# A change to a kernel

A Trainium2 kernel in Tile. Each change is traced through the code before it is run; then its result is given, and at the end why.

## The inputs

The reference program's inputs, by name, type and shape:

~~~text
L0_attn_a_x: float32 [8, 512, 256]
L0_attn_a_W_q: float32 [256, 256]
L0_attn_a_W_k: float32 [256, 256]
L0_attn_a_W_v: float32 [256, 256]
L0_attn_b_q_w: float32 [16, 64, 256]
L0_attn_b_q_b: float32 [16, 1, 64]
L0_attn_b_k_w: float32 [16, 64, 256]
L0_attn_b_k_b: float32 [16, 1, 64]
L0_attn_b_v_w: float32 [16, 64, 256]
L0_attn_b_v_b: float32 [16, 1, 64]
L0_attn_b_l_w: float32 [256, 1024]
L0_attn_b_l_b: float32 [1, 256]
L0_ffn_W_r: float32 [256, 256]
L0_ffn_W_k: float32 [256, 256]
L0_ffn_W_v: float32 [256, 256]
L0_ffn_mu_r: float32 [256]
L0_ffn_mu_k: float32 [256]
~~~

## The kernel

This version passes the check below.

~~~python
from contextlib import ExitStack
import concourse.bass as bass
import concourse.tile as tile
from concourse import mybir
from concourse._compat import with_exitstack
from concourse.masks import make_identity
F32 = mybir.dt.float32
AF = mybir.ActivationFunctionType
ALU = mybir.AluOpType
AX = mybir.AxisListType
P = 128
B, S, D = 8, 512, 256
H, HD = 16, 64
NT = S // P
KC = D // P
NP = H // 2
HS = S // 2
LN_EPS = 1e-5
NORM_EPS = 1e-12
BANK = 1.72
FFN = 1.1 + 6 * BANK
FAST = BANK / 2
BANKS = 4
X_LANDS = 12.0
PASS = {"T": 0.3, "A": 0.1, "V": 0.1, "G": 0.1}
class Steps:
    def __init__(self, gen, due, lead):
        self.gen, self.due, self.rank = gen, due, due - lead
        self.advance(None)
    def advance(self, end):
        try:
            step = self.gen.send(end)
        except StopIteration:
            self.live = False
            return
        self.live = True
        self.on, self.cost, self.ready = step[:3]
        self.gate = step[3] if len(step) > 3 else -1
        self.mark = step[4] if len(step) > 4 else None
class Order:
    def __init__(self):
        self.free = {"T": 0.0, "A": 0.0, "V": 0.0, "G": 0.0}
        self.chains, self.period, self.spent = [], -1, 0.0
        self.marks = {None: 0.0}
        self.banks, self.current = [], None
    @property
    def now(self):
        return self.free["T"]
    def add(self, gen, due, lead=0):
        self.chains.append(Steps(gen, due, lead))
    def place(self, on, us, ready):
        self.free[on] = max(self.free[on], ready) + us
        return self.free[on] + PASS[on]
    def take(self):
        while not self.vacant():
            self.run(self.banks[-BANKS])
        self.banks.append(self.current)
    def give(self):
        self.banks = [None if c is self.current else c for c in self.banks]
    def vacant(self):
        return len(self.banks) < BANKS or self.banks[-BANKS] is None
    def start(self, c):
        return max(c.ready, self.free[c.on], self.marks[c.mark])
    def run(self, c):
        if c.on == "T":
            self.spent += c.cost
        end = self.place(c.on, c.cost, max(c.ready, self.marks[c.mark]))
        outer, self.current = self.current, c
        c.advance(end)
        self.current = outer
        if not c.live:
            self.chains.remove(c)
    def able(self, most=99.0):
        return [
            c for c in self.chains
            if c.mark in self.marks and c.gate <= self.period
            and (c.on != "T" or c.cost <= most and self.vacant())
        ]
    def first(self, a):
        c = min(a, key=self.start)
        same = [d for d in a if d.on == c.on and self.start(d) <= self.start(c) + 0.4]
        return min(same, key=lambda d: (d not in self.banks, d.rank))
    def fill(self, budget=0.0, slack=1.0):
        begin = self.spent
        late = {"V": slack, "A": slack, "G": slack + 2.0}
        while True:
            a = [
                c for c in self.able(2 * (budget - (self.spent - begin)))
                if (self.start(c) <= self.now + 0.2 if c.on == "T"
                    else self.start(c) + c.cost <= self.now + late[c.on])
            ]
            if not a:
                return
            self.run(self.first(a))
    def until(self, period):
        while any(c.due <= period for c in self.chains):
            self.run(self.first(self.able()))
    def finish(self):
        self.period = 10**6
        while self.chains:
            self.run(self.first(self.able()))
@with_exitstack
def kernel_body(ctx: ExitStack, tc: tile.TileContext, a: dict, out: bass.AP):
    nc = tc.nc
    const = ctx.enter_context(tc.tile_pool(name="const", bufs=1))
    res = ctx.enter_context(tc.tile_pool(name="res", bufs=4))
    one = ctx.enter_context(tc.tile_pool(name="one", bufs=1))
    two = ctx.enter_context(tc.tile_pool(name="two", bufs=2))
    small = ctx.enter_context(tc.tile_pool(name="small", bufs=8))
    epool = ctx.enter_context(tc.tile_pool(name="epool", bufs=6))
    cpool = ctx.enter_context(tc.tile_pool(name="cpool", bufs=6))
    heads = ctx.enter_context(tc.tile_pool(name="heads", bufs=3))
    parts = ctx.enter_context(tc.tile_pool(name="parts", bufs=2))
    ps_sc = ctx.enter_context(tc.tile_pool(name="ps_sc", bufs=2, space=bass.MemoryType.PSUM))
    ps_mm = ctx.enter_context(tc.tile_pool(name="ps_mm", bufs=BANKS, space=bass.MemoryType.PSUM))
    ctx.enter_context(tc.manual_schedule())
    order = Order()
    x, asked = {}, {}
    def load_x(b, queues=None):
        x[b] = res.tile([P, NT, D], F32, tag="x", name=f"x_{b}")
        asked[b] = order.now
        rows = a["x"][b].rearrange("(t p) d -> p t d", p=P)
        if queues is None:
            nc.sync.dma_start(out=x[b], in_=rows)
        else:
            for t in range(NT):
                queues[t % len(queues)].dma_start(out=x[b][:, t, :], in_=rows[:, t, :])
            asked[b] -= X_LANDS
    def weight(name, shape, queue):
        t = const.tile(shape, F32, tag=name, name=name)
        queue.dma_start(out=t, in_=a[name])
        return t
    load_x(0, [nc.sync, nc.scalar])
    wkv = const.tile([P, KC, 2 * D], F32, tag="wkv", name="wkv")
    for kc in range(KC):
        (nc.sync, nc.scalar)[kc].dma_start(out=wkv[:, kc, :], in_=a["wkv"][:, kc, :])
    load_x(1)
    wq = weight("wq", [P, KC, D], nc.scalar)
    mu = weight("mu", [P, 2, KC], nc.gpsimd)
    fk = weight("fk", [P, KC, D], nc.sync)
    fr = weight("fr", [P, KC, D], nc.scalar)
    fv = weight("fv", [P, KC, D], nc.sync)
    ident = const.tile([P, P], F32, tag="ident", name="ident")
    make_identity(nc, ident)
    neg_half = const.tile([P, 4], F32, tag="neg_half", name="neg_half")
    nc.gpsimd.memset(neg_half, -0.5)
    mean_s = const.tile([P, P], F32, tag="mean_s", name="mean_s")
    nc.gpsimd.memset(mean_s, 1.0 / S)
    bias = const.tile([P, 2, NP], F32, tag="bias", name="bias")
    nc.gpsimd.dma_start(out=bias[:, 0, :], in_=a["qb"])
    nc.gpsimd.dma_start(out=bias[:, 1, :], in_=a["kb"])
    aq = weight("aq", [P, KC, H * HD], nc.sync)
    ak = weight("ak", [P, KC, H * HD], nc.scalar)
    av = weight("av", [P, KC, H * HD], nc.sync)
    vb = const.tile([P, H * HD], F32, tag="vb", name="vb")
    lb = const.tile([P, 1, D], F32, tag="lb", name="lb")
    dbias = const.tile([P, 2, NP // 2], F32, tag="dbias", name="dbias")
    dvb = const.tile([P, 2, 2 * P], F32, tag="dvb", name="dvb")
    nc.gpsimd.dma_start(out=vb, in_=a["vb"].partition_broadcast(P))
    nc.gpsimd.dma_start(out=lb[:, 0, :], in_=a["lb"].partition_broadcast(P))
    def bank(name):
        order.take()
        return ps_mm.tile([P, 512], F32, tag="mm", name=name)
    sets = {}
    def buffers(own):
        if own not in sets:
            s = {
                n: one.tile([P, 2, 512], F32, tag=f"{n}{own}", name=f"{n}{own}")
                for n in ("xn", "xr", "xk")
            }
            s["ka"], s["r"] = s["xn"], s["xk"]
            s["xp"] = one.tile([P, 2, KC, HS + 1], F32, tag=f"xp{own}", name=f"xp{own}")
            nc.gpsimd.memset(s["xp"][:, 0, :, 0:1], 0.0)
            sets[own] = s
        return sets[own]
    def chunks(t, h):
        return t[:, h, :].rearrange("p (k s) -> p k s", k=KC)
    def tiles(t, h):
        return t[:, h, :].rearrange("p (t d) -> p t d", t=2)
    def normed_t(src, name, s, h, dst, ready, gate=-1):
        ready = yield "V", 1.15, ready
        mv = small.tile([P, 2, 2], F32, tag="mv", name=f"mv_{name}_{h}")
        for u in range(2):
            st = small.tile([P, 6], F32, tag="st", name=f"st_{name}_{h}_{u}")
            nc.vector.bn_stats(st, src[:, 2 * h + u, :])
            nc.vector.bn_aggr(mv[:, u, :], st)
        ready = yield "G", 0.95, ready
        rstd = small.tile([P, 2], F32, tag="rstd", name=f"rstd_{name}_{h}")
        nc.gpsimd.tensor_scalar(rstd, mv[:, :, 1], LN_EPS, 1.0, ALU.add, ALU.mult)
        nc.gpsimd.tensor_tensor(rstd, rstd, neg_half[:, :2], ALU.pow)
        ready = yield "V", 0.72, ready
        xn = tiles(s["xn"], h)
        for u in range(2):
            nc.vector.tensor_scalar(
                xn[:, u, :], src[:, 2 * h + u, :], mv[:, u, 0:1], rstd[:, u : u + 1],
                ALU.subtract, ALU.mult,
            )
        ready = yield "T", 0.55, ready, gate
        ps = bank(f"tr_{name}_{h}").rearrange("p (k s) -> p k s", k=KC)
        for kc in range(KC):
            for u in range(2):
                nc.tensor.transpose(
                    ps[:, kc, u * P : (u + 1) * P], xn[:, u, kc * P : (kc + 1) * P], ident
                )
        ready = yield "A", 0.65, ready
        to = dst()
        if h == 0 and to is None:
            nc.scalar.copy(s["xp"][:, 1, :, 0:1], ps[:, :, HS - 1 : HS])
        if to is None:
            to = s["xp"][:, h, :, 1:]
        nc.scalar.copy(to, ps)
        order.give()
        order.marks[name, h] = ready
        return ready
    def rows(name, lhs, rhs):
        ps = bank(name)
        n = len(lhs)
        for u in range(2):
            for i in range(n):
                nc.tensor.matmul(
                    ps[:, u * D : (u + 1) * D],
                    lhsT=lhs[i][:, u * P : (u + 1) * P],
                    rhs=rhs[i],
                    start=(i == 0),
                    stop=(i == n - 1),
                )
        return ps
    def chunks_of(w):
        return [w[:, kc, :] for kc in range(KC)]
    def half_of(xb, h):
        return xb[:, 2 * h : 2 * h + 2, :].rearrange("p t d -> p (t d)")
    def ffn(xb, name, s, h, ready, add_on):
        ready = yield from normed_t(xb, name, s, h, lambda: None, ready)
        ready = yield "G", 1.05, ready, -1, (name, 0)
        xp = s["xp"][:, h]
        xr, xk = chunks(s["xr"], h), chunks(s["xk"], h)
        nc.gpsimd.tensor_tensor(xr, xp[:, :, 1:], xp[:, :, :HS], ALU.subtract)
        for i, dst in ((1, xk), (0, xr)):
            ready = yield "V", 0.84, ready
            for kc in range(KC):
                nc.vector.scalar_tensor_tensor(
                    dst[:, kc, :], xr[:, kc, :], mu[:, i, kc : kc + 1], xp[:, kc, :HS],
                    ALU.mult, ALU.add,
                )
            if i == 1:
                mixed = ready
        done = yield "T", BANK, mixed
        ps = bank(f"k_{name}_{h}")
        for dc in range(KC):
            for kc in range(KC):
                nc.tensor.matmul(
                    ps[:, dc * HS : (dc + 1) * HS], lhsT=fk[:, kc, dc * P : (dc + 1) * P],
                    rhs=xk[:, kc, :], start=(kc == 0), stop=(kc == KC - 1),
                )
        done = yield "A", 0.6, done
        ka, r = s["ka"][:, h, :], s["r"][:, h, :]
        nc.scalar.activation(ka, ps, AF.Relu)
        squared = yield "V", 0.7, done
        nc.vector.scalar_tensor_tensor(ka, ps, 0.5, ka, ALU.mult, ALU.mult)
        order.give()
        ready = yield "T", BANK, ready
        ps = rows(f"r_{name}_{h}", chunks_of(xr), chunks_of(fr))
        yield "A", 0.6, ready
        nc.scalar.activation(r, ps, AF.Tanh, scale=0.5)
        order.give()
        ready = yield "T", BANK, squared
        ps = rows(f"o_{name}_{h}", chunks_of(chunks(s["ka"], h)), chunks_of(fv))
        ready = yield "V", 0.7, ready
        nc.vector.scalar_tensor_tensor(r, r, 1.0, ps, ALU.add, ALU.mult)
        order.give()
        return (yield from add_to(xb, h, r, ready, add_on))
    def add_to(xb, h, r, ready, add_on):
        ready = yield *(("V", 0.7) if add_on is nc.vector else ("G", 1.3)), ready
        xt = half_of(xb, h)
        add_on.tensor_tensor(xt, xt, r, ALU.add)
        return ready
    xta, vh, fronts = {}, {}, set()
    halves, means = {}, {}
    def both(key):
        halves[key] = halves.get(key, 0) + 1
        return halves[key] == 2
    def add_front(b):
        if b < B and (b < 2 or b - 1 in fronts) and b in x:
            for h in range(2):
                order.add(linear(b, h), *due_of(b))
    def due_of(b):
        return (-1 if b == 0 else NP * b - 4), NP
    def adder(b):
        return nc.vector if b < 2 else nc.gpsimd
    def power(dst, src, b, h, i, ready):
        ready = yield "G", 0.95, ready
        nc.gpsimd.tensor_scalar(dst, src, NORM_EPS**2, 1.0, ALU.max, ALU.mult)
        nc.gpsimd.tensor_tensor(dst, dst, neg_half[:, :2], ALU.pow)
        return ready
    def linear(b, h):
        xb, s = x[b], buffers(b == 1)
        ready = yield from normed_t(
            xb, f"a{b}", s, h, lambda: s["xp"][:, h, :, 1:], asked[b] + X_LANDS
        )
        xt, kv = s["xp"][:, h, :, 1:], tiles(s["ka"], h)
        ss = small.tile([P, 2], F32, tag="ss", name=f"ssk_{b}_{h}")
        arrived = ready
        for u in range(2):
            ready = yield "T", BANK, arrived
            ps = bank(f"kv_{b}_{h}_{u}")
            for kc in range(KC):
                nc.tensor.matmul(
                    ps, lhsT=xt[:, kc, u * P : (u + 1) * P], rhs=wkv[:, kc, :],
                    start=(kc == 0), stop=(kc == KC - 1),
                )
            ready = yield "A", 0.96, ready
            vs = two.tile([P, D], F32, tag="av", name=f"av_{b}_{h}_{u}")
            nc.scalar.copy(vs, ps[:, D:])
            sq = one.tile([P, D], F32, tag="sq", name=f"sqk_{b}_{h}_{u}")
            nc.scalar.activation(sq, ps[:, :D], AF.Square, accum_out=ss[:, u : u + 1])
            if u == 1:
                order.add(queries(b, h), *due_of(b))
            ready = yield "V", 0.42, ready
            nc.vector.tensor_mul(kv[:, u, :], ps[:, :D], vs)
            order.give()
        rn = small.tile([P, 2], F32, tag="rn", name=f"rnk_{b}_{h}")
        ready = yield from power(rn, ss, b, h, 0, ready)
        for u in range(2):
            ready = yield "V", 0.45, ready
            if b not in means:
                means[b] = kv[:, u, :]
                nc.vector.tensor_scalar(means[b], kv[:, u, :], rn[:, u : u + 1], None, ALU.mult)
            else:
                nc.vector.scalar_tensor_tensor(
                    means[b], kv[:, u, :], rn[:, u : u + 1], means[b], ALU.mult, ALU.add
                )
        if both(f"a{b}"):
            order.add(mean(b, ready), *due_of(b))
    def queries(b, h):
        s = buffers(b == 1)
        xt = s["xp"][:, h, :, 1:]
        ready = yield "T", BANK, order.marks[f"a{b}", h]
        ps = rows(f"q_{b}_{h}", chunks_of(xt), chunks_of(wq))
        ready = yield "A", 1.8, ready
        ss = small.tile([P, 2], F32, tag="ss", name=f"ssq_{b}_{h}")
        for u in range(2):
            sq = one.tile([P, D], F32, tag="sq", name=f"sqq_{b}_{h}_{u}")
            nc.scalar.activation(
                sq, ps[:, u * D : (u + 1) * D], AF.Square, accum_out=ss[:, u : u + 1]
            )
        nc.scalar.copy(s["r"][:, h, :], ps)
        order.give()
        rn = small.tile([P, 2], F32, tag="rnq", name=f"rnq_{b}_{h}")
        ready = yield from power(rn, ss, b, h, 1, ready)
        halves[b, h] = rn
        order.marks["q", b, h] = ready
    def mean(b, ready):
        ready = yield "T", 0.43, ready
        ps = bank(f"gf_{b}")
        nc.tensor.matmul(ps[:, :D], lhsT=mean_s, rhs=means[b], start=True, stop=True)
        ready = yield "A", 0.4, ready
        gf = one.tile([P, D], F32, tag="gf", name=f"gf_{b}")
        nc.scalar.copy(gf, ps[:, :D])
        order.give()
        for h in range(2):
            order.add(front(b, h, gf, ready), *due_of(b))
    def front(b, h, gf, ready):
        xb, s = x[b], buffers(b == 1)
        ready = yield "V", 0.84, ready, -1, ("q", b, h)
        rn, qs = halves[b, h], tiles(s["r"], h)
        for u in range(2):
            nc.vector.scalar_tensor_tensor(
                qs[:, u, :], qs[:, u, :], rn[:, u : u + 1], gf, ALU.mult, ALU.mult
            )
        ready = yield from add_to(xb, h, s["r"][:, h, :], ready, adder(b))
        ready = yield from ffn(xb, f"f{b}", s, h, ready, adder(b))
        def to():
            if b not in xta:
                xta[b] = two.tile([P, KC, S], F32, tag="xta", name=f"xta_{b}")
            return xta[b][:, :, h * HS : (h + 1) * HS]
        ready = yield from normed_t(xb, f"n{b}", s, h, to, ready, NP * (b - 1) - 3)
        if not both(f"f{b}"):
            if b == 0:
                order.add(values(0, 0), 0)
        else:
            if b:
                order.add(sums_of_rows(b, ready), NP * b - 3)
            fronts.add(b)
            if b:
                add_front(b + 1)
        yield "G", 1.3, ready
        xh = xb[:, 2 * h : 2 * h + 2, :]
        nc.gpsimd.tensor_tensor(xh, xh, lb.to_broadcast([P, 2, D]), ALU.add)
    xts, blocks = {}, {}
    def sums_of_weights(w, tag, split):
        s = const.tile([P, 3, H * HD // 2], F32, tag=tag, name=tag)
        blocks[tag] = s
        v = [split(w[:, kc, :]) for kc in range(KC)]
        (a11, a21), (a12, a22) = v
        s1, s2, s4 = (s[:, i, :].rearrange("p (g c) -> p g c", g=a11.shape[1]) for i in range(3))
        for dst, x0, x1, op in (
            (s1, a21, a22, ALU.add), (s2, s1, a11, ALU.subtract), (s4, a12, s2, ALU.subtract),
            (a21, a11, a21, ALU.subtract),
        ):
            ready = yield "G", 1.3, 0.0
            nc.gpsimd.tensor_tensor(dst, x0, x1, op)
        order.marks[tag] = ready
    def sums_of_rows(b, ready):
        (b11, b12), (b21, b22) = (
            (xta[b][:, kc, :HS], xta[b][:, kc, HS:]) for kc in range(KC)
        )
        for i in range(4):
            ready = yield "G", 0.7, ready, NP * (b - 1) + 5
            if i == 0:
                t = xts[b] = one.tile([P, 3, HS], F32, tag="xts", name=f"xts_{b}")
            dst, x0, x1 = (
                (t[:, 1, :], b22, b12), (b12, b12, b11), (t[:, 0, :], b22, b12),
                (t[:, 2, :], b21, t[:, 0, :]),
            )[i]
            nc.gpsimd.tensor_tensor(dst, x0, x1, ALU.subtract)
        order.marks["xts", b] = ready
    def blocks_of_rows(b):
        t = xts[b]
        return [
            xta[b][:, 0, :HS], xta[b][:, 1, :HS], xta[b][:, 1, HS:], t[:, 2, :],
            xta[b][:, 0, HS:], t[:, 0, :], t[:, 1, :],
        ]
    def blocks_of_weights(w, sums, split, g):
        n = split(w[:, 0, :])[0].shape[2]
        (a11, s3), (a12, a22) = (
            [v[:, g, :] for v in split(w[:, kc, :])] for kc in range(KC)
        )
        s1, s2, s4 = (sums[:, i, g * n : (g + 1) * n] for i in range(3))
        return [a11, a12, s4, a22, s1, s2, s3]
    def seven(name, mul, c, begin, join):
        (c11, c12), (c21, c22) = c
        def product(n):
            ready = yield "T", FAST, 0.0
            ps = bank(f"m{n}_{name}")
            mul(ps, n - 1)
            return ps.rearrange("p (u s) -> p u s", u=2), ready
        ps, ready = yield from product(1)
        u1 = yield from begin(ps, c11, ready)
        ps, ready = yield from product(6)
        u2 = yield "V", 0.7, max(ready, u1)
        nc.vector.tensor_tensor(c12, ps, c11, ALU.add)
        order.give()
        ps, ready = yield from product(2)
        p2 = yield "A", 0.6, ready
        a2 = parts.tile([P, 2, HS], F32, tag="part", name=f"part_{name}")
        nc.scalar.copy(a2, ps)
        order.give()
        ps, ready = yield from product(7)
        u3 = yield from join(ps, c21, c12, max(ready, u2))
        ps, ready = yield from product(5)
        ready = yield "A", 0.6, ready
        nc.scalar.copy(c22, ps)
        order.give()
        u4 = yield "G", 1.3, max(ready, u3)
        nc.gpsimd.tensor_tensor(c12, c12, c22, ALU.add)
        u7 = yield "G", 1.3, u4
        nc.gpsimd.tensor_tensor(c22, c22, c21, ALU.add)
        ps, ready = yield from product(3)
        yield "V", 0.7, max(ready, u4)
        nc.vector.tensor_tensor(c12, ps, c12, ALU.add)
        order.give()
        ps, ready = yield from product(4)
        yield "V", 0.7, max(ready, u7)
        nc.vector.tensor_tensor(c21, ps, c21, ALU.add)
        order.give()
        yield "G", 1.3, p2
        nc.gpsimd.tensor_tensor(c11, c11, a2, ALU.add)
    def split_pairs(w):
        v = w.rearrange("p (g i c) -> p g i c", i=2, c=P)
        return v[:, :, 0, :], v[:, :, 1, :]
    def split_values(w):
        v = w.rearrange("p (g i c) -> p g i c", i=2, c=2 * P)
        return v[:, :, 0, :], v[:, :, 1, :]
    def project_pairs(g):
        b, p = divmod(g, NP)
        lhs = [
            blocks_of_weights(w, blocks[tag], split_pairs, p // 2)
            for w, tag in ((aq, "sums_q"), (ak, "sums_k"))
        ]
        rhs = blocks_of_rows(b)
        for i in range(2):
            qk[g + i] = heads.tile([P, 2, S], F32, tag="qk", name=f"qk_{g + i}")
        def mul(ps, n):
            for w in range(2):
                nc.tensor.matmul(
                    ps[:, w * HS : (w + 1) * HS], lhsT=lhs[w][n], rhs=rhs[n],
                    start=True, stop=True,
                )
        def begin(ps, dst, ready):
            ready = yield "A", 0.82, ready
            for w in range(2):
                nc.scalar.activation(
                    dst[:, w, :], ps[:, w, :], AF.Identity, bias=bias[:, w, p : p + 1]
                )
            order.give()
            return ready
        def join(ps, dst, part, ready):
            ready = yield "V", 0.84, ready
            for w in range(2):
                nc.vector.scalar_tensor_tensor(
                    dst[:, w, :], ps[:, w, :], dbias[:, w, p // 2 : p // 2 + 1], part[:, w, :],
                    ALU.add, ALU.add,
                )
            order.give()
            return ready
        c = [[qk[g + i][:, :, j * HS : (j + 1) * HS] for j in range(2)] for i in range(2)]
        yield from seven(f"qk_{g}", mul, c, begin, join)
    def values_fast(b, half):
        rhs = blocks_of_weights(av, blocks["sums_v"], split_values, half)
        lhs = blocks_of_rows(b)
        v = vh[b, half] = one.tile([P, NT, 512], F32, tag=f"v{half}", name=f"v_{b}_{half}")
        def mul(ps, n):
            for u in range(2):
                nc.tensor.matmul(
                    ps[:, u * HS : (u + 1) * HS], lhsT=lhs[n][:, u * P : (u + 1) * P],
                    rhs=rhs[n], start=True, stop=True,
                )
        def spread(row):
            return row.unsqueeze(1).to_broadcast([P, 2, 256])
        def begin(ps, dst, ready):
            ready = yield "V", 0.7, ready
            nc.vector.tensor_tensor(
                dst, ps, spread(vb[:, half * 512 : half * 512 + 256]), ALU.add
            )
            order.give()
            return ready
        def join(ps, dst, part, ready):
            ready = yield "V", 0.7, ready
            nc.vector.tensor_tensor(dst, ps, spread(dvb[:, half, :]), ALU.add)
            order.give()
            ready = yield "G", 1.3, ready
            nc.gpsimd.tensor_tensor(dst, dst, part, ALU.add)
            return ready
        c = [
            [v[:, 2 * j : 2 * j + 2, i * 256 : (i + 1) * 256] for j in range(2)] for i in range(2)
        ]
        yield from seven(f"v_{b}_{half}", mul, c, begin, join)
    def values(b, half):
        cols = slice(half * 512, half * 512 + 512)
        for t in range(NT):
            done = yield "T", BANK, 0.0, -1, (f"n{b}", t // 2)
            if t == 0:
                vh[b, half] = one.tile([P, NT, 512], F32, tag=f"v{half}", name=f"v_{b}_{half}")
            ps = bank(f"v_{b}_{half}_{t}")
            for kc in range(KC):
                nc.tensor.matmul(
                    ps, lhsT=xta[b][:, kc, t * P : (t + 1) * P], rhs=av[:, kc, cols],
                    start=(kc == 0), stop=(kc == KC - 1),
                )
            if t == NT - 1:
                order.add(sums_of_rows(b, done), 0)
            yield "V", 0.7, done
            nc.vector.tensor_tensor(vh[b, half][:, t, :], ps, vb[:, cols], ALU.add)
            order.give()
        for w, tag, split in (
            (aq, "sums_q", split_pairs), (ak, "sums_k", split_pairs), (av, "sums_v", split_values)
        ):
            order.add(sums_of_weights(w, tag, split), 2 if w is av else 1)
    ctxt = {}
    def project_out(b, half):
        pairs = range(half * NP // 2, (half + 1) * NP // 2)
        lead = 2 * NP * (b == B - 1)
        for tp in range(NT // 2):
            ready = yield "T", 2 * BANK, 0.0, NP * b + 4 + 4 * half
            ps = rows(
                f"y_{b}_{half}_{tp}",
                [ctxt[b, p][:, tp * HS : (tp + 1) * HS] for p in pairs],
                [al[:, p, :] for p in pairs],
            )
            ready = yield "V", 0.7, ready
            xt = half_of(x[b], tp)
            nc.vector.tensor_tensor(xt, ps, xt, ALU.add)
            order.give()
            if half == 1:
                order.add(tail(b, tp, ready), NP * (b + 2) + 1, lead)
        if half == 0:
            order.add(project_out(b, 1), NP * b + 10, lead)
    def tail(b, h, ready):
        last = b == B - 1
        add_on = nc.vector if last else nc.gpsimd
        yield from ffn(x[b], f"g{b}", buffers(not last), h, ready, add_on)
        ts = slice(2 * h, 2 * h + 2)
        rows_out = out[b].rearrange("(t p) d -> p t d", p=P)
        nc.sync.dma_start(out=rows_out[:, ts, :], in_=x[b][:, ts, :])
        if both(f"g{b}") and b + 4 < B:
            load_x(b + 4)
            add_front(b + 4)
    qk, es, sums, vsc = {}, {}, {}, {}
    def project(g, which):
        b, p = divmod(g, NP)
        w = (aq, ak)[which]
        if g not in qk:
            qk[g] = heads.tile([P, 2, S], F32, tag="qk", name=f"qk_{g}")
        dst = qk[g][:, which, :]
        ps = bank(f"qk_{g}_{which}")
        for kc in range(KC):
            nc.tensor.matmul(
                ps, lhsT=w[:, kc, p * P : (p + 1) * P], rhs=xta[b][:, kc, :],
                start=(kc == 0), stop=(kc == KC - 1),
            )
        at = bias[:, which, p : p + 1]
        if which == 1:
            nc.vector.tensor_scalar(dst, ps, at, None, ALU.add)
        else:
            nc.scalar.activation(dst, ps, AF.Identity, bias=at)
        order.place("AV"[which], 0.75, order.place("T", BANK, 0.0))
    def scores(g, c):
        qt, kt = qk[g][:, 0, :], qk[g][:, 1, :]
        if c == 0:
            sums[g] = small.tile([P, NT, 2], F32, tag="sums", name=f"sums_{g}")
        ps = ps_sc.tile([P, 2, S], F32, tag="sc", name=f"sc_{g}_{c}")
        for m in range(2):
            keys = slice(c * P + m * HD, c * P + (m + 1) * HD)
            for j in range(2):
                hs = slice(j * HD, (j + 1) * HD)
                nc.tensor.matmul(
                    ps[m * HD : (m + 1) * HD, j, :], lhsT=kt[hs, keys], rhs=qt[hs, :],
                    start=True, stop=True,
                )
        nm = small.tile([P, 2], F32, tag="nm", name=f"nm_{g}_{c}")
        nc.vector.tensor_reduce(nm, ps, AX.X, ALU.max, negate=True)
        e = epool.tile([P, 2, S], F32, tag="e", name=f"e_{g}_{c}")
        for j in range(2):
            nc.scalar.activation(
                e[:, j, :], ps[:, j, :], AF.Exp, bias=nm[:, j : j + 1],
                accum_out=sums[g][:, c, j : j + 1],
            )
        es[g, c] = e
        return order.place("A", 1.36, order.place("V", 1.22, order.place("T", 0.86, 0.0)))
    def scale_v(g, ready):
        b, p = divmod(g, NP)
        ready = yield "V", 0.2, ready
        rs = small.tile([P, NT, 2], F32, tag="rs", name=f"rs_{g}")
        nc.vector.reciprocal(rs, sums[g])
        yield "G", 1.05, ready
        vs = vsc[g] = two.tile([P, NT, 2, HD], F32, tag="vs", name=f"vs_{g}")
        cols = slice((p % 4) * P, (p % 4 + 1) * P)
        nc.gpsimd.tensor_tensor(
            vs,
            vh[b, p // 4][:, :, cols].rearrange("p t (j d) -> p t j d", j=2),
            rs.unsqueeze(3).to_broadcast([P, NT, 2, HD]),
            ALU.mult,
        )
    def context(g):
        cx = [bank(f"cx_{g}_{m}") for m in range(2)]
        for c in range(NT):
            for m in range(2):
                ks = slice(m * HD, (m + 1) * HD)
                for j in range(2):
                    nc.tensor.matmul(
                        cx[m][j * HD : (j + 1) * HD, :], lhsT=vsc[g][ks, c, j, :],
                        rhs=es[g, c][ks, j, :], start=(c == 0), stop=(c == NT - 1),
                    )
        b, p = divmod(g, NP)
        ct = cpool.tile([P, S], F32, tag="ctx", name=f"ctx_{g}")
        nc.scalar.copy(ct, cx[0])
        nc.vector.tensor_tensor(ct, cx[1], ct, ALU.add)
        ctxt[b, p] = ct
        order.place("V", 0.7, order.place("A", 0.6, order.place("T", 3.43, 0.0)))
    G = B * NP
    add_front(0)
    add_front(1)
    order.until(-1)
    al = weight("al", [P, NP, D], nc.sync)
    load_x(2)
    load_x(3)
    add_front(2)
    nc.vector.tensor_scalar(bias[:, 0, :], bias[:, 0, :], HD**-0.5, None, ALU.mult)
    halves_of = bias.rearrange("p w (g i) -> p w g i", i=2)
    nc.vector.tensor_tensor(dbias, halves_of[:, :, :, 1], halves_of[:, :, :, 0], ALU.subtract)
    halves_of = vb.rearrange("p (g i c) -> p g i c", i=2, c=2 * P)
    nc.gpsimd.tensor_tensor(dvb, halves_of[:, :, 1, :], halves_of[:, :, 0, :], ALU.subtract)
    for kc in range(KC):
        nc.scalar.mul(aq[:, kc, :], aq[:, kc, :], HD**-0.5)
    order.place("A", 2.0, 0.0)
    for g in range(2):
        project(g, 0)
        project(g, 1)
    def fast(g):
        b, at = divmod(g + 2, NP)
        if g == 1:
            order.add(project_pairs(2), g)
        elif at % 2 == 0 and g > 0 and b < B:
            order.add(project_pairs(g + 2), g)
        elif g % NP == 3:
            order.add(values_fast(g // NP, 1), g)
        elif g % NP == 7 and g < G - 1:
            order.add(values_fast(g // NP + 1, 0), g)
    total = B * (2.2 + 6 * BANK + 42 * FAST + 0.43 + 8 * BANK + 2 * FFN) - 4 * BANK - 2 * FFN
    total -= 6 * FAST
    for g in range(G + 1):
        order.period = g
        if g % NP == 4 and g < G:
            order.add(project_out(g // NP, 0), g + 2)
        if g < G:
            scores(g, 0)
            scores(g, 1)
            order.fill(3.4, 6.0) if g == 0 else order.fill(0, 4.0)
        if g > 0:
            context(g - 1)
            order.fill()
        if g < G:
            scores(g, 2)
            ready = scores(g, 3)
            order.fill(0, 3.0)
            share = (total - order.spent) / (G - g)
            begin = order.spent
            order.add(scale_v(g, ready), g)
            fast(g)
            order.until(g)
            if g < G - 1:
                order.fill(share - (order.spent - begin))
            else:
                order.fill(order.free["G"] - order.now, 4.0)
    order.finish()
def kernel(**inputs):
    import numpy as np
    import concourse.bacc as bacc
    from concourse.bass_utils import run_bass_kernel_spmd
    i = {k: np.asarray(v) for k, v in inputs.items()}
    def chunks(w):
        return np.ascontiguousarray(w.reshape(-1, P, w.shape[1]).transpose(1, 0, 2))
    def per_row(v):
        return np.ascontiguousarray(v.reshape(-1, P).T)
    A, F, T = "L0_attn_a_", "L0_ffn_", "L0_attn_b_"
    heads = {k: i[T + k + "_w"].reshape(H * HD, D).T for k in "qkv"}
    arrays = {
        "x": np.ascontiguousarray(i[A + "x"]),
        "wkv": chunks(np.concatenate([i[A + "W_k"].T, i[A + "W_v"].T], axis=1)),
        "wq": chunks(i[A + "W_q"].T),
        "fr": chunks(i[F + "W_r"].T),
        "fk": chunks(i[F + "W_k"].T),
        "fv": chunks(i[F + "W_v"].T),
        "mu": np.ascontiguousarray(
            np.stack([per_row(i[F + "mu_r"]), per_row(i[F + "mu_k"])], axis=1)
        ),
        "aq": chunks(heads["q"]),
        "ak": chunks(heads["k"]),
        "av": chunks(heads["v"]),
        "qb": per_row(i[T + "q_b"]),
        "kb": per_row(i[T + "k_b"]),
        "vb": np.ascontiguousarray(i[T + "v_b"].reshape(-1)),
        "al": chunks(i[T + "l_w"].T),
        "lb": np.ascontiguousarray(i[T + "l_b"].reshape(-1)),
    }
    nc = bacc.Bacc("TRN2", target_bir_lowering=False, num_devices=1)
    args = {
        k: nc.dram_tensor(f"in_{k}", v.shape, mybir.dt.from_np(v.dtype), kind="ExternalInput").ap()
        for k, v in arrays.items()
    }
    out = nc.dram_tensor("out_0", (B, S, D), F32, kind="ExternalOutput").ap()
    with tile.TileContext(nc) as tc:
        kernel_body(tc, args, out)
    r = run_bass_kernel_spmd(nc, [{f"in_{k}": v for k, v in arrays.items()}], core_ids=[0])
    return r.results[0]["out_0"]
~~~

## The check

Each version is built for the chip and then run in the instruction-level simulator with its race detector on. The run must end, and the outputs must be finite and agree with the reference within bounds. A version can fail by a data race, a semaphore race, a deadlock, NaN or inf, wrong values, a read of memory that it has not written, or a refusal by the build. The simulator fills memory that was never written with NaN and refuses most reads of bytes that still belong to an earlier tile. Tile gives a tile its slot at its first write; tiles of one tag take their slots in the order in which the code first writes them, while other ready work may be reordered; a deadlock over slots is found when the kernel is built. The race detector takes semaphore waits and drains, with what follows from them, as order. Queue order serves between TensorE's matmuls and transposes, except in the row-tile case below; on another engine it does not order a compute instruction's write after an earlier compute instruction's read, whatever the distance. It also counts as data races, when nothing orders them, two engines on one PSUM bank and 32-partition quadrant, reads included; two matmuls from different row tiles of one tiling mode into one bank and quadrant; and two Pool instructions in which different Q7 cores both read or both write the same 16 partitions, the cores being counted from each operand's start partition. A wait on an engine's compute instruction covers its earlier compute instructions. Most reads of SBUF or PSUM bytes last written under another tensor's name are refused, padding included.

## Change 1, to the kernel above

~~~diff
--- before.py
+++ after.py
@@ -373,13 +373,13 @@
             if b not in xta:
                 xta[b] = two.tile([P, KC, S], F32, tag="xta", name=f"xta_{b}")
             return xta[b][:, :, h * HS : (h + 1) * HS]
-        ready = yield from normed_t(xb, f"n{b}", s, h, to, ready, NP * (b - 1) - 3)
+        ready = yield from normed_t(xb, f"n{b}", s, h, to, ready, NP * (b - 1) - 2)
         if not both(f"f{b}"):
             if b == 0:
                 order.add(values(0, 0), 0)
         else:
             if b:
-                order.add(sums_of_rows(b, ready), NP * b - 3)
+                order.add(sums_of_rows(b, ready), NP * b - 2)
             fronts.add(b)
             if b:
                 add_front(b + 1)
@@ -405,7 +405,7 @@
             (xta[b][:, kc, :HS], xta[b][:, kc, HS:]) for kc in range(KC)
         )
         for i in range(4):
-            ready = yield "G", 0.7, ready, NP * (b - 1) + 5
+            ready = yield "G", 0.7, ready, NP * (b - 1) + 6
             if i == 0:
                 t = xts[b] = one.tile([P, 3, HS], F32, tag="xts", name=f"xts_{b}")
             dst, x0, x1 = (
@@ -427,10 +427,10 @@
         )
         s1, s2, s4 = (sums[:, i, g * n : (g + 1) * n] for i in range(3))
         return [a11, a12, s4, a22, s1, s2, s3]
-    def seven(name, mul, c, begin, join):
+    def seven(name, sums, mul, c, begin, join):
         (c11, c12), (c21, c22) = c
         def product(n):
-            ready = yield "T", FAST, 0.0
+            ready = yield "T", FAST, 0.0, -1, sums[n > 1]
             ps = bank(f"m{n}_{name}")
             mul(ps, n - 1)
             return ps.rearrange("p (u s) -> p u s", u=2), ready
@@ -463,8 +463,9 @@
         yield "V", 0.7, max(ready, u7)
         nc.vector.tensor_tensor(c21, ps, c21, ALU.add)
         order.give()
-        yield "G", 1.3, p2
+        ready = yield "G", 1.3, p2
         nc.gpsimd.tensor_tensor(c11, c11, a2, ALU.add)
+        order.marks[name] = ready
     def split_pairs(w):
         v = w.rearrange("p (g i c) -> p g i c", i=2, c=P)
         return v[:, :, 0, :], v[:, :, 1, :]
@@ -477,13 +478,12 @@
             blocks_of_weights(w, blocks[tag], split_pairs, p // 2)
             for w, tag in ((aq, "sums_q"), (ak, "sums_k"))
         ]
-        rhs = blocks_of_rows(b)
         for i in range(2):
             qk[g + i] = heads.tile([P, 2, S], F32, tag="qk", name=f"qk_{g + i}")
         def mul(ps, n):
             for w in range(2):
                 nc.tensor.matmul(
-                    ps[:, w * HS : (w + 1) * HS], lhsT=lhs[w][n], rhs=rhs[n],
+                    ps[:, w * HS : (w + 1) * HS], lhsT=lhs[w][n], rhs=blocks_of_rows(b)[n],
                     start=True, stop=True,
                 )
         def begin(ps, dst, ready):
@@ -504,15 +504,14 @@
             order.give()
             return ready
         c = [[qk[g + i][:, :, j * HS : (j + 1) * HS] for j in range(2)] for i in range(2)]
-        yield from seven(f"qk_{g}", mul, c, begin, join)
+        yield from seven(f"qk_{g}", ("sums_k", ("xts", b)), mul, c, begin, join)
     def values_fast(b, half):
         rhs = blocks_of_weights(av, blocks["sums_v"], split_values, half)
-        lhs = blocks_of_rows(b)
         v = vh[b, half] = one.tile([P, NT, 512], F32, tag=f"v{half}", name=f"v_{b}_{half}")
         def mul(ps, n):
             for u in range(2):
                 nc.tensor.matmul(
-                    ps[:, u * HS : (u + 1) * HS], lhsT=lhs[n][:, u * P : (u + 1) * P],
+                    ps[:, u * HS : (u + 1) * HS], lhsT=blocks_of_rows(b)[n][:, u * P : (u + 1) * P],
                     rhs=rhs[n], start=True, stop=True,
                 )
         def spread(row):
@@ -534,7 +533,7 @@
         c = [
             [v[:, 2 * j : 2 * j + 2, i * 256 : (i + 1) * 256] for j in range(2)] for i in range(2)
         ]
-        yield from seven(f"v_{b}_{half}", mul, c, begin, join)
+        yield from seven(f"v_{b}_{half}", ("sums_v", ("xts", b)), mul, c, begin, join)
     def values(b, half):
         cols = slice(half * 512, half * 512 + 512)
         for t in range(NT):
@@ -549,9 +548,10 @@
                 )
             if t == NT - 1:
                 order.add(sums_of_rows(b, done), 0)
-            yield "V", 0.7, done
+            ready = yield "V", 0.7, done
             nc.vector.tensor_tensor(vh[b, half][:, t, :], ps, vb[:, cols], ALU.add)
             order.give()
+        order.marks[f"v_{b}_{half}"] = ready
         for w, tag, split in (
             (aq, "sums_q", split_pairs), (ak, "sums_k", split_pairs), (av, "sums_v", split_values)
         ):
@@ -632,7 +632,7 @@
         ready = yield "V", 0.2, ready
         rs = small.tile([P, NT, 2], F32, tag="rs", name=f"rs_{g}")
         nc.vector.reciprocal(rs, sums[g])
-        yield "G", 1.05, ready
+        yield "G", 1.05, ready, -1, f"v_{b}_{p // 4}"
         vs = vsc[g] = two.tile([P, NT, 2, HD], F32, tag="vs", name=f"vs_{g}")
         cols = slice((p % 4) * P, (p % 4 + 1) * P)
         nc.gpsimd.tensor_tensor(
@@ -678,14 +678,13 @@
         project(g, 1)
     def fast(g):
         b, at = divmod(g + 2, NP)
-        if g == 1:
-            order.add(project_pairs(2), g)
-        elif at % 2 == 0 and g > 0 and b < B:
-            order.add(project_pairs(g + 2), g)
-        elif g % NP == 3:
-            order.add(values_fast(g // NP, 1), g)
-        elif g % NP == 7 and g < G - 1:
-            order.add(values_fast(g // NP + 1, 0), g)
+        if at % 2 == 0 and b < B and g >= 0:
+            order.add(project_pairs(g + 2), g + 1)
+        b, at = divmod(g, NP)
+        if at == 2:
+            order.add(values_fast(b, 1), g + 2)
+        elif at == 6 and b < B - 1:
+            order.add(values_fast(b + 1, 0), g + 2)
     total = B * (2.2 + 6 * BANK + 42 * FAST + 0.43 + 8 * BANK + 2 * FFN) - 4 * BANK - 2 * FFN
     total -= 6 * FAST
     for g in range(G + 1):
~~~

### Trace

1. The diff in order.
   - The `n{b}` transpose gate moves from 8(b-1)-3 to 8(b-1)-2 (tag `xta`, 2 slots).
   - `sums_of_rows(b)` becomes due at 8b-2 and gated at 8(b-1)+6 = 8b-2 (tag `xts`, 1 slot).
   - `seven` takes `sums`, waits on marks before its products and sets `marks[name]`.
   - `project_pairs` and `values_fast` look up row blocks inside `mul`.
   - `values` sets mark `v_0_0`, and `scale_v` waits on `v_{b}_{half}`.
   - `fast` starts pairs at even g with due g+1, and values at g%8 = 2 and 6 with due g+2.
   - No shape, PSUM tag or pool size changes, and no engine instruction is added.

2. `xta` gate. The slot of `xta_b` last held `xta_{b-2}`. The latest readers of batch b-2 are its pair products, the last added at g = 8(b-1)-4 with due 8(b-1)-3, and `values_fast(b-2, 1)`, due 8(b-2)+4. `until` has emitted both before period 8(b-1)-2. For b = 2, the last pairs of batch 0 are added at 4, due 5, and the gate is 6. The front is due at 8b-4, so the gate opens six periods earlier. For b = 0 and 1 the gates are -10 and -2, both open at period -1, so the prologue emits as before.

3. `xts` with one slot, and the in-place write to `b12`. The last reader of `xts_{b-1}` is the pair chain added at 8b-4, due 8b-3. `sums_of_rows(b)` cannot step before 8b-2. The first write of `xts_b` therefore follows every reader of the old tile in code order, so no slot cycle forms. For batch 0 the gate is -2. `project(0..1)` must read the unmodified `xta[0]`, and that relation rests on `values(0, 0)` ending after the prologue, which this diff does not move.

4. Does each product see finished sums? `sums[n > 1]` gives `sums_k` (or `sums_v`) for product 1 and `("xts", b)` for the other six. The steps are sequential, so products 6, 2, 7 and the rest have both marks behind them. `sums_q` is not waited on by name. It is added ahead of `sums_k`, has the same rank and runs on the same engine. Every q and k step has ready 0.0, so both pass the `fill` filter or neither does, and the tie goes to the chain added first, q. All four q steps come before the first k step, so q4 precedes the mark of `sums_k`.

5. Product 1 calls `blocks_of_rows(b)[0]`, which builds the whole list and reads `xts[b]`. Could the key be absent? At g = 8b-2, for example 6, `sums_of_rows(1)` becomes eligible when `order.period` is set. `fill(0, 4.0)`, `fill()` and `fill(0, 3.0)` all precede `fast(6)`, with GpSimd allowances of 6, 3 and 5 us. Its first step costs 0.7, has an old `ready` and sets `xts[1]`. Only a GpSimd backlog above about 6 us would keep it out. That is unproved but improbable. In batch 0 product 1 waits for eight GpSimd weight steps, while the row chain has the better rank 0.

6. `blocks[tag]` is still read when the `project_pairs` generator starts, inside `order.add`. That now happens in `fast(0)`, before `order.until(0)`. The key is set when `values(0, 0)` ends, whose due is 0, so nothing forces it earlier. Is it done by then?
   - `values` needs T steps t = 0..3, the last two after mark `("n0", 1)`. Steps 0 and 1 can go in the prologue once half 0 is transposed.
   - Front(0,1) then has only its 1.3 us bias add left, so steps 2 and 3 remain.
   - `fill(3.4, 6.0)` admits T steps of 1.72. The bound is 6.8, then 2(3.4-1.72) = 3.36, then below zero: exactly two steps.
   - The values T step has ready 0.0, so it starts at `now` whenever its V step has been emitted, and V has 6 us of slack.
   - Against it, front(1) chains have rank -4 and win a tie on T if one holds a ready T step. That would leave `values` unfinished and give a KeyError in the build.

   The budget of 3.4 fits the two remaining steps. The exact state of batch 1 after the prologue cannot be closed by a line, so this stays open as the main risk.

7. Slots of `qk`, three in `heads`. At g = 0, `qk_0` is fully read by `scores(0, 3)` before `fast(0)`. `qk_1`, `qk_2` and `qk_3` fill three slots. In period 1 `scores(1, c)` reads `qk_1` while the chain may still run, and `until(1)` ends the chain before `scores(2, 0)`. At a middle trip, g = 20, pairs 22 and 23 coexist with 21, again three. At g = 62, b = 8 stops the branch.

8. `parts`, two slots. Pair chains live over g..g+1 and never overlap each other. Value chains run 8b+2..8b+4 and 8b+6..8b+8. At g = 4 the values chain and pairs(6) may both hold one tile, which makes two. The third first write follows the last GpSimd read of a finished chain in code order.

9. `v0` and `v1`, one slot each. `values_fast(b, 1)` starts at 8b+2, and the last reader of `v1` was `scale_v(8b-1)`, due 8b-1. `values_fast(b+1, 0)` starts at 8b+6, after `scale_v(8b+3)`. `scale_v(8b+8)` reads `vh` only after its mark, and both chains are due in that period, so `until` completes the producer and then the scaling before `context(8b+8)`. The mark follows the last GpSimd add to `c11`; the final V writes of `c12` and `c21` are earlier steps of the generator.

10. Can `until` or `take` find nothing to run? A chain holding a bank always has an unmarked A or V step next, since `give` comes before the next `product`. `take` therefore never advances a chain waiting on a mark. A marked chain's producer is live and due no later: `sums_k` at 1 for pairs due 1, `sums_v` at 2 for values due 4. That closes the starvation question.

11. Hardware rules. Matmul operands are the same slices as before and GpSimd touches no PSUM. Bank sharing is handed over by tile slots as earlier, and each matmul pair starts and stops its own disjoint columns, so cleared bits spoil no open sum, as the Trainium skill's PSUM page describes.

12. Weighing. Gates and dues shift together by one period, and the new marks cover moved readers. The riskiest new access is `blocks[tag]` in `fast(0)`, supported by `order.fill(3.4, 6.0)` but not forced; next is `xts[b]` in product 1, covered by three fills. A missing key would stop the build. The forecast is a pass, with that build failure as the alternative.

Verdict before the run: it passes the check (chance of passing: 66 in 100).

### Result

The version passed the check.

## Why change 1 passed

A near version deadlocked:

~~~text
DeadlockException: Deadlock detected!
Tile xts_1_1259 (needed by I-1260, InstTensorTensor from kernel.py::415) is waiting for a slot of tag 'xts' of pool 'one' (bufs=1); all of that tag's slots are held by xts_0_585.
If the tiles on a line above must be live at the same time, raise bufs= for their tag or give some of them another tag.
  line 751, in kernel: with tile.TileContext(nc) as tc:
~~~

From that version to this one:

~~~diff
--- before.py
+++ after.py
@@ -374,5 +374,5 @@
                 xta[b] = two.tile([P, KC, S], F32, tag="xta", name=f"xta_{b}")
             return xta[b][:, :, h * HS : (h + 1) * HS]
-        ready = yield from normed_t(xb, f"n{b}", s, h, to, ready, NP * (b - 1) - 3)
+        ready = yield from normed_t(xb, f"n{b}", s, h, to, ready, NP * (b - 1) - 2)
         if not both(f"f{b}"):
             if b == 0:
@@ -380,5 +380,5 @@
         else:
             if b:
-                order.add(sums_of_rows(b, ready), NP * b - 3)
+                order.add(sums_of_rows(b, ready), NP * b - 2)
             fronts.add(b)
             if b:
@@ -406,5 +406,5 @@
         )
         for i in range(4):
-            ready = yield "G", 0.7, ready, NP * (b - 1) + 5
+            ready = yield "G", 0.7, ready, NP * (b - 1) + 6
             if i == 0:
                 t = xts[b] = one.tile([P, 3, HS], F32, tag="xts", name=f"xts_{b}")
~~~

The tightest place is tag `xts`, which has one slot in pool `one`. The new `fast` adds the last pair chain of batch 0, `project_pairs(6)`, at g = 4 with due g + 1 = 5. Its products read `xts[0]` through `blocks_of_rows(b)`. `order.until(5)` is only called late in period 5, so those reads may still be unwritten in the code when the fills of period 5 run.

The near version let `sums_of_rows(1)` start there, at `NP * (b - 1) + 5` = 5. Its first write of `xts_1` could then be placed ahead of remaining reads of `xts_0`. The message shows this: `xts_1_1259`, needed by I-1260, waits for a slot held by `xts_0_585`. The blocked readers are likely the later products of `project_pairs(6)`; the message does not name them.

This version's gate `NP * (b - 1) + 6` is 6, after `until(5)` has ended that chain. In general the last pair chain of batch b-1 is due at 8b-3 and the gate is 8b-2. The due moves to `NP * b - 2` as well, so `until` never demands a chain that its gate still holds back. The `xta` gate moves for the same reason: `xta_2` reuses a slot of `xta_0`, which `project_pairs(6)` also reads.

The deciding rule is from the code and the message: with one slot, and each engine's order fixed by `tc.manual_schedule()`, the new tile's first write must follow in the code every read of the old tile that waits for work written behind that write on its engine.

On a chip. No chip run of this version is shown, and a pass in the simulator leaves that open.

The trace in hindsight. Step 3 decided it: "cannot step before 8b-2" against a last reader due at 8b-3. For batch 1 this is 6 against 5, and the near version's deadlock confirms that the margin of one period is needed. Step 2 did the same for `xta`, also 6 against 5. The pass settles the two doubts left open: in step 6, `blocks[tag]` existed when `fast(0)` started `project_pairs(2)`; in step 5, `xts[b]` existed before product 1 in every batch. Both rest on the cost model's fills, not on a line that forces them, so they hold for these costs; other costs are not run.

To carry over. When a change lets a chain of reads end one period later, recompute the last reader's due against the gate of the next tile's first write in each tag it reads, the one-slot tag first, and where that chain's own due would fall below its gate, move the due with the gate.
